# A change to a kernel

A Trainium2 kernel in raw Bass. Each change is traced through the code before it is run; then its result is given, and at the end why.

## The inputs

The reference program's inputs, by name, type and shape:

~~~text
x: float32 [12500, 160]
src: int32 [212500]
dst: int32 [212500]
edge_attr_3: float32 [212500, 3]
edge_attr_4: float32 [212500, 4]
edge_attr_64: float32 [212500, 64]
node_vec1: float32 [12500, 1]
L0_gnn_ln1_w0: float32 [64]
L0_gnn_ln1_b0: float32 [64]
L0_gnn_ln1_w1: float32 [32]
L0_gnn_ln2_w0: float32 [64]
L0_gnn_ln2_b0: float32 [64]
L0_gnn_ln2_w1: float32 [32]
L0_gnn_msrc_ws: float32 [64, 64]
L0_gnn_msrc_wv: float32 [32, 32]
L0_gnn_mdst_ws: float32 [64, 64]
L0_gnn_mdst_bs: float32 [64]
L0_gnn_mdst_wv: float32 [32, 32]
L0_gnn_rw1: float32 [64, 64]
L0_gnn_rb1: float32 [64]
L0_gnn_rg1: float32 [64]
L0_gnn_rbe1: float32 [64]
L0_gnn_rw2: float32 [64, 64]
L0_gnn_rb2: float32 [64]
L0_gnn_rg2: float32 [64]
L0_gnn_rbe2: float32 [64]
L0_gnn_rw3: float32 [64, 224]
L0_gnn_roff: float32 [224]
L0_gnn_lin_ws: float32 [96, 128]
L0_gnn_lin_bs: float32 [128]
L0_gnn_lin_wv: float32 [128, 32]
L0_gnn_alpha_dot: float32 [8, 8]
L0_gnn_proj_ws: float32 [64, 64]
L0_gnn_proj_bs: float32 [64]
L0_gnn_proj_wv: float32 [32, 32]
L0_gnn_f1_ws: float32 [64, 192]
L0_gnn_f1_bs: float32 [192]
L0_gnn_f1_wv: float32 [32, 64]
L0_gnn_f2_ws: float32 [128, 64]
L0_gnn_f2_bs: float32 [64]
L0_gnn_f2_wv: float32 [64, 32]
L1_gnn_lin1_ws: float32 [64, 64]
L1_gnn_lin1_wv: float32 [32, 32]
L1_gnn_fc_w1: float32 [64, 64]
L1_gnn_fc_w2: float32 [64, 224]
L1_gnn_sc_ws: float32 [64, 96]
L1_gnn_sc_wv: float32 [32, 32]
L1_gnn_lin2_ws: float32 [96, 96]
L1_gnn_lin2_wv: float32 [128, 32]
~~~

## The kernel

This version passes the check below. Parts that the changes do not touch are left out, as marked.

~~~python
from contextlib import ExitStack
import numpy as np
import concourse.bass as bass
from concourse import mybir
F32 = mybir.dt.float32
I32 = mybir.dt.int32
BF16 = mybir.dt.bfloat16
ALU = mybir.AluOpType
ACT = mybir.ActivationFunctionType
AX = mybir.AxisListType
P = 128
Q = 32
NODES, EDGES = 12500, 212500
S, V, D = 64, 32, 3
VD = V * D
# ... lines 16 to 18 left out
TILES = -(-EDGES // P)
BLOCKS = -(-NODES // P)
UNIT = 4
ITER = 2 * UNIT
ITERS = -(-(TILES + BLOCKS - 1) // ITER)
STEPS = ITERS * ITER
STEP_COLS = -(-(STEPS + 2 * ITER) // P)
TABLE = STEP_COLS * P
NB = 7
NODE_ITERS = BLOCKS // NB
assert NODE_ITERS * NB == BLOCKS
EPS = 1e-5
# ... lines 31 to 36 stand in the diff
PAIR_TABLE = PAIR_COLS * P
TABLES = "natural_log_exp_and_others"
SILU_TABLES = "silu_and_others"
KEYED = HEADS + 1
MSG = FEAT + HEADS
CHAN = 2 * S + VD + V + VD
CONV_ROW = S + 4 * V
REC = 6
AGG_A, AGG_B = S + VD + V + P, 2 * P
AGG = AGG_A + AGG_B
# ... lines 47 to 53 left out
class Arena:
# ... lines 55 to 58 left out
    def sb(self, name, shape, dt=F32):
        return self.ctx.enter_context(self.nc.sbuf_tensor(f"{self.tag}_{name}", shape, dt))
    def banks(self):
        return self.ctx.enter_context(self.nc.psum_tensor(f"{self.tag}_banks", [P, 8, 512], F32))
    def sem(self, name):
        self.sems.append(self.nc.alloc_semaphore(f"{self.tag}_{name}"))
        return self.sems[-1]
# ... lines 66 to 68 left out
class Chain:
    def __init__(self, engine, sem, turn=0, per=0):
        self.engine, self.sem, self.base, self.n, self.per = engine, sem, turn * per, 0, per
    def link(self, ins):
        self.n += 1
        ins.then_inc(self.sem, 1)
        self.engine.wait_ge(self.sem, self.base + self.n)
    def close(self):
        assert self.n == self.per, (self.n, self.per)
def hold(engine, passed, *waits):
    for s, value in waits:
        engine.wait_ge(s, value)
    engine.sem_inc(passed, 1)
def load_kron(eng, done, dst, row, col, w):
    k, m = w.shape
    for d in range(D):
        eng.dma_start(dst[row + d:row + D * k:D, col + d:col + D * m:D], w,
                      allow_slow_non_contiguous=True).then_inc(done, 16)
    return D * 16
def load_planes(eng, done, dst, col, w, planes):
    k, m = w.shape
    for n, d in enumerate(planes):
        eng.dma_start(dst[d:D * k:D, col + n * m:col + n * m + m], w).then_inc(done, 16)
    return len(planes) * 16
def row_of(v):
    return v.rearrange("(a n) -> a n", a=1)
def col_of(v):
# ... lines 96 to 102 stand in the diff
        bi = a.sb("bi", [P, 2, tiles], I32)
        bf = a.sb("bf", [P, 2, tiles])
        count = a.sb("count", [P, tiles])
        upto = a.sb("upto", [P, tiles])
        start = a.sb("start", [P, tiles])
        shift = a.sb("shift", [P, tiles])
        dshift = a.sb("dshift", [P, tiles])
        ones = a.sb("ones", [P, tiles])
# ... lines 111 to 118 stand in the diff
        with nc.Block() as block:
            @block.sync
            def _(sp):
                sp.dma_start(di[:, 0, :], spread(dst_first)).then_inc(loaded, 16)
                sp.dma_start(di[:, 1, :], spread(dst_last)).then_inc(loaded, 16)
                sp.wait_ge(table_done, 1)
                for n, where in enumerate((step_tile, step_block)):
                    sp.dma_start(where.rearrange("(c p) -> p c", p=P), ti[:, n, :],
                                 allow_slow_non_contiguous=True).then_inc(stored, 16)
                sp.dma_start(step_base.rearrange("(c p) -> p c", p=P), tf[:, 2, :],
                             allow_slow_non_contiguous=True).then_inc(stored, 16)
                sp.wait_ge(stored, 48)
            @block.gpsimd
            def _(pool):
                nc.gpsimd.iota(si[:, :], pattern=[[P, cols]], base=0, channel_multiplier=1).then_inc(numbered, 1)
            @block.vector
            def _(dve):
                v = nc.vector
                c = Chain(dve, counted)
                v.memset(ones[:, :], 1.0)
# ... lines 139 to 145 stand in the diff
                c.link(v.scalar_tensor_tensor(count[:, :], bf[:, 1, :], 1.0, bf[:, 0, :], ALU.add, ALU.subtract))
                c.link(v.tensor_tensor_scan(upto[:, :], ones[:, :], count[:, :], 0.0, ALU.mult, ALU.add))
                c.link(v.tensor_tensor(start[:, :], upto[:, :], count[:, :], ALU.subtract))
                c.link(v.tensor_tensor(shift[:, :], bf[:, 0, :], start[:, :], ALU.subtract))
                v.tensor_copy(dshift[:, 0:1], shift[:, 0:1])
# ... lines 151 to 164 stand in the diff
    c.link(v.tensor_scalar(mu[:, :], mu[:, :], -1.0 / S, None, ALU.mult))
    c.link(v.tensor_tensor(cs[:, :, 0:S], x[:, :, 0:S], bc(mu[:, :], 2, S), ALU.add))
    v.tensor_tensor(sq[:, :, 0:S], cs[:, :, 0:S], cs[:, :, 0:S], ALU.mult)
    c.link(v.tensor_tensor(sq[:, :, S:FEAT], x[:, :, S:FEAT], x[:, :, S:FEAT], ALU.mult))
    v.tensor_reduce(stat[:, 0, :], sq[:, :, 0:S], AX.X, ALU.add)
# ... lines 170 to 187 left out
        cols = slice(b % 4 * P, b % 4 * P + P)
        t.transpose(banks[0:VD, 2 + b // 4, cols], src[:, b, S:FEAT], ident[:, :])
        last = t.transpose(banks[0:S, b // 4, cols], src[:, b, 0:S], ident[:, :])
    return last
def turned(banks, rows, first):
    for n, cols in enumerate((4 * P, (NB - 4) * P)):
        yield banks[0:rows, first + n, 0:cols], slice(n * 4 * P, n * 4 * P + cols)
# ... lines 195 to 199 left out
def phase_nodes_in(nc, x, w, src_table, dst_feat):
    with ExitStack() as ctx:
# ... lines 202 to 219 left out
        (cleared, ident_ready, zeroed, weights, x_ready, summed, rooted, normed, turned_pe, turned_sb, mapped,
         dst_kept, src_kept, stored, dve_chain, act_chain, sp_passed) = (a.sem(n) for n in (
             "cleared", "ident_ready", "zeroed", "weights", "x_ready", "summed", "rooted", "normed", "turned_pe",
             "turned_sb", "mapped", "dst_kept", "src_kept", "stored", "dve_chain", "act_chain", "sp_passed"))
        xr = x.rearrange("(i j p) f -> i p j f", j=NB, p=P)
        tr = src_table.rearrange("(i j p) f -> i p j f", j=NB, p=P)
        with nc.Block() as block:
# ... lines 227 to 231 left out
            def _(sp):
# ... lines 233 to 244 left out
                with sp.Fori(0, NODE_ITERS) as i:
                    sp.dma_start(xb[:, :, :], xr[i]).then_inc(x_ready, 16)
                    hold(sp, sp_passed, (src_kept, i + 1))
                    sp.dma_start(tr[i], out[:, :, :]).then_inc(stored, 16)
                    hold(sp, sp_passed, (stored, 16 * i + 16))
            @block.vector
            def _(dve):
                v = nc.vector
                v.memset(dst_feat[:, BLOCKS, :], 0.0)
                with dve.Fori(0, NODE_ITERS) as i:
# ... lines 255 to 261 left out
                    for b in range(NB):
                        p = banks[:, (4 + b) % 8, :]
                        v.tensor_tensor(dst_feat[:, bass.ds(i * NB + b, 1), 0:S].rearrange("p a f -> p (a f)"),
                                        p[:, S:2 * S], bias[:, :], ALU.add)
                        last = v.tensor_copy(dst_feat[:, bass.ds(i * NB + b, 1), S:FEAT].rearrange("p a f -> p (a f)"),
# ... lines 267 to 303 left out
def phase_edges(nc, attention, x_table, esT, src_dst, geometry, step_tile, step_block, step_base, w,
# ... lines 305 to 313 left out
    with ExitStack() as ctx:
# ... lines 315 to 330 left out
        tiles_sb = a.sb("tiles_sb", [1, TABLE], I32)
        blocks_sb = a.sb("blocks_sb", [1, TABLE], I32)
# ... lines 333 to 335 left out
        idx = [a.sb(f"idx{h}", [P, UNIT, 2], I32) for h in range(2)]
# ... lines 337 to 357 left out
        names = ("cleared ident_ready zeroed weights prepared tables prep_chain es_landed x_done v_done sq_done "
                 "log_done rs_done xn_done z_done e_done u_done r_done h_done df_done rel_done oh_done "
                 "ohT_done oht_done val_done key_done gsq_done glen_done glog_done gr_done yx_done m_done madd_done w_done "
                 "wev_done p_done dot_done cross_done prod_done bt_done bev_done lin_done act_post ty_done "
                 "ea_done u2_done r2_done sl_done ad_done post_done agg_done acc_done first_ready sp_passed pool_passed").split()
        sem = {n: a.sem(n) for n in names}
        (cleared, ident_ready, zeroed, weights, prepared, tables, prep_chain, es_landed, x_done, v_done, sq_done,
         log_done, rs_done, xn_done, z_done, e_done, u_done, r_done, h_done, df_done, rel_done, oh_done,
         ohT_done, oht_done, val_done, key_done, gsq_done, glen_done, glog_done, gr_done, yx_done, m_done, madd_done, w_done,
         wev_done, p_done, dot_done, cross_done, prod_done, bt_done, bev_done, lin_done, act_post, ty_done,
         ea_done, u2_done, r2_done, sl_done, ad_done, post_done, agg_done, acc_done, first_ready, sp_passed, pool_passed) = (sem[n] for n in names)
        idx_landed = [a.sem(f"idx_landed{h}") for h in range(2)]
        geo_landed = [a.sem(f"geo_landed{h}") for h in range(2)]
        src_landed = [a.sem(f"src_landed{h}") for h in range(2)]
        msg_stored = [a.sem(f"msg_stored{h}") for h in range(2)]
        key_stored = [a.sem(f"key_stored{h}") for h in range(2)]
# ... lines 374 to 377 left out
        with nc.Block() as block:
            @block.sync
            def _(sp):
                def load(dst, source, slow=False):
                    sp.dma_start(dst, source, allow_slow_non_contiguous=slow).then_inc(weights, 16)
                    n_weights[0] += 16
                sp.dma_start(tiles_sb[:, :], row_of(step_tile)).then_inc(tables, 16)
                sp.dma_start(blocks_sb[:, :], row_of(step_block)).then_inc(tables, 16)
                sp.dma_start(base[:, :], spread(step_base)).then_inc(tables, 16)
                if attention:
                    for h in range(2):
                        sp.dma_start(dummy[:, 0:1], row_of(step_base)[:, 0:1]).then_inc(msg_stored[h], 16)
                        sp.wait_ge(msg_stored[h], 16)
                        sp.dma_start(dummy[:, 0:1], row_of(step_base)[:, 0:1]).then_inc(key_stored[h], 16)
# ... lines 392 to 394 left out
                for h in range(2):
                    r = slice(h * S, h * S + S)
                    load(w_last[r, :], w["w_last"])
                    for n in range(layers):
                        load(net[n][r, r], w["net"][n])
                    if attention:
                        for n in range(2):
                            for col, name in enumerate(("rb", "rg", "rbe")):
                                load(net_cols[r, n, col:col + 1], col_of(w[name][n]))
                if attention:
                    for n in range(2):
                        load(rb_rows[:, n, :], spread(w["rb"][n]))
                load(w_a[0:S, V:V + ls], w["lin_ws"][0:S, :])
                load(w_a[S:2 * S, 0:V], w["lin_wv"][0:S, :])
                load(w_b[VD:P, 0:ls], w["lin_ws"][S:S + V, :])
                n_weights[0] += load_kron(sp, weights, w_b, 0, ls, w["lin_wv"][S:S + V, :])
                n_weights[0] += load_kron(sp, weights, w_c, 0, 0, w["lin_wv"][S + V:S + 2 * V, :])
                if attention:
                    for part in range(3):
                        load(rows3[part * Q:part * Q + 1, 0, :], row_of(w["roff"]))
                        load(rows3[part * Q:part * Q + 1, 1, 0:2 * S], row_of(w["lin_bs"]))
                    load(adot[:, :], w["adot"].rearrange("h k -> (h k)").rearrange("(a n) -> a n", a=1).broadcast_to([P, S]))
                sp.wait_ge(tables, 48)
                sp.wait_ge(weights, n_weights[0])
                sp.sem_inc(first_ready, 1)
                def tile_of(step):
                    return sp.value_load(tiles_sb[0:1, bass.ds(step, 1)], min_val=0, max_val=TILES - 1)
                def load_es(j):
                    for u in range(ITER):
                        t = tile_of(ITER * j + u)
                        sp.dma_start(es[u // UNIT * S:u // UNIT * S + S, u % UNIT * P:u % UNIT * P + P],
                                     esT[bass.ds(t, 1), :, :].rearrange("a r p -> (a r) p")).then_inc(es_landed, 16)
# ... lines 427 to 438 left out
                def store(k, h):
                    hold(sp, sp_passed, (post_done, k + 1))
                    sp.dma_start(messages[:, bass.ds(UNIT * k, UNIT), :], msg[h][:, :, :]).then_inc(msg_stored[h], 16)
                    sp.dma_start(keyed[:, bass.ds(UNIT * k, UNIT), :], key[h][:, :, :]).then_inc(key_stored[h], 16)
# ... lines 443 to 448 left out
                with sp.Fori(0, ITERS) as i:
                    for h in range(2):
# ... lines 451 to 453 left out
                        load_half(k, h, wait_idx, lambda: hold(sp, sp_passed, (prod_done, k - 1)))
# ... lines 455 to 496 left out
            def _(pe):
# ... lines 498 to 508 left out
                def turn_onehot(k, h):
                    pe.wait_ge(oh_done, k + 1)
# ... lines 511 to 563 left out
                def aggregate(k, h):
                    pe.wait_ge(post_done, k + 1)
                    pe.wait_ge(acc_done, UNIT * k + 1)
# ... lines 567 to 605 left out
            def _(act):
# ... lines 607 to 645 left out
                def channels_out(k):
                    for c, rows in enumerate((P, P, VD)):
                        act.wait_ge(bt_done, 3 * k + c + 1)
                        s.activation(chT[0:rows, c, :], banks[0:rows, BT + c % 2, :], ACT.Copy).then_inc(bev_done, 1)
# ... lines 650 to 698 left out
            def _(dve):
# ... lines 700 to 729 left out
                else:
# ... lines 731 to 740 left out
                    v.memset(sums[:, :, :], 0.0).then_inc(acc_done, 1)
                v.memset(rowsum[:, :, :], 0.0).then_inc(prepared, 1)
                def one_hots(k, h, i):
# ... lines 744 to 746 left out
                    v.tensor_tensor(rel[:, :], dstf[:, :], base[:, bass.ds(UNIT * k, UNIT)], ALU.subtract).then_inc(rel_done, 1)
                    dve.wait_ge(rel_done, k + 1)
                    for u in range(UNIT):
                        last = v.tensor_scalar(onehot[h][:, u * P:u * P + P], number[:, :], rel[:, u:u + 1], None, ALU.is_equal)
                    last.then_inc(oh_done, 1)
                    if attention:
                        v.tensor_scalar(valid[:, 0, :], rel[:, :], 0.0, None, ALU.is_ge).then_inc(val_done, 1)
                        dve.wait_ge(val_done, 2 * k + 1)
                        v.scalar_tensor_tensor(valid[:, 1, :], rel[:, :], float(P - 1), valid[:, 0, :],
                                               ALU.is_le, ALU.mult).then_inc(val_done, 1)
# ... lines 757 to 796 left out
                def products(k, h):
# ... lines 798 to 802 left out
                    v.tensor_tensor(p0[:, :, :, :], mv, bc(y[:, :, 0:3], 2, V), ALU.mult).then_inc(p_done, 1)
                    v.tensor_tensor(p1[:, :, :, :], mv, bc(y[:, :, 1:4], 2, V), ALU.mult)
                    v.tensor_tensor(p2[:, :, :, :], mv, bc(y[:, :, 2:5], 2, V), ALU.mult).then_inc(p_done, 1)
                    dve.wait_ge(p_done, 2 * k + 2)
                    v.tensor_reduce(dot[:, :, :], p0[:, :, :, :], AX.X, ALU.add).then_inc(dot_done, 1)
                    dve.wait_ge(dot_done, k + 1)
# ... lines 809 to 860 left out
                def accumulate(k):
                    bs = [dve.value_load(blocks_sb[0:1, bass.ds(UNIT * k + u, 1)], min_val=0, max_val=BLOCKS)
                          for u in range(UNIT)]
                    for u in range(UNIT):
                        if u % 2 == 0:
                            dve.wait_ge(agg_done, 2 * k + u // 2 + 1)
                        at = sums[:, bass.ds(bs[u], 1), :].rearrange("p a f -> p (a f)")
                        dve.wait_ge(acc_done, UNIT * k + u + 1)
                        v.tensor_tensor(at, at, banks[:, (BM, BV)[u // 2], u % 2 * mcols:u % 2 * mcols + mcols],
                                        ALU.add).then_inc(acc_done, 1)
# ... lines 871 to 913 left out
def phase_softmax(nc, keyed):
    L = STEPS
    with ExitStack() as ctx:
# ... lines 917 to 922 left out
        run = a.sb("run", [P, HEADS, L])
# ... lines 924 to 928 left out
        (cleared, ident_ready, edge_set, loaded, chain, ends_ready, ends_turned, carried, enter_turned, shifted,
         exped, stored) = (a.sem(n) for n in (
             "cleared", "ident_ready", "edge_set", "loaded", "chain", "ends_ready", "ends_turned", "carried",
             "enter_turned", "shifted", "exped", "stored"))
        rows = keyed.rearrange("(q l) f -> q l f", l=L)
        with nc.Block() as block:
# ... lines 935 to 939 left out
            def _(sp):
                sp.dma_start(kd[:, :, :], rows).then_inc(loaded, 16)
# ... lines 942 to 947 left out
                sp.dma_start(rows, kd[:, :, :]).then_inc(stored, 16)
                sp.wait_ge(stored, 16)
# ... lines 950 to 1000 left out
def phase_attend(nc, messages, keyed, step_block, step_base, sums):
    BANK = 3
    with ExitStack() as ctx:
# ... lines 1004 to 1007 left out
        blocks_sb = a.sb("blocks_sb", [1, TABLE], I32)
# ... lines 1009 to 1013 left out
        (tables, numbered, rel_done, oh_done, wm_done, agg_done, acc_done, sp_passed) = (a.sem(n) for n in (
            "tables", "numbered", "rel_done", "oh_done", "wm_done", "agg_done", "acc_done", "sp_passed"))
        landed = [a.sem(f"landed{h}") for h in range(2)]
        view = keyed.rearrange("(s p) f -> p s f", p=P)
        with nc.Block() as block:
            @block.sync
            def _(sp):
                sp.dma_start(blocks_sb[:, :], row_of(step_block)).then_inc(tables, 16)
                sp.dma_start(base[:, :], spread(step_base)).then_inc(tables, 16)
                def load(j, h):
                    sp.dma_start(msg[h][:, :, :], messages[:, bass.ds(ITER * j, ITER), :]).then_inc(landed[h], 16)
                    sp.dma_start(kd[h][:, :, :], view[:, bass.ds(ITER * j, ITER), :]).then_inc(landed[h], 16)
# ... lines 1026 to 1054 left out
            def _(pe):
                t = nc.tensor
                def aggregate(j, h):
                    pe.wait_ge(oh_done, j + 1)
                    pe.wait_ge(wm_done, j + 1)
                    if not isinstance(j, int):
                        pe.wait_ge(acc_done, ITER * (j - 1))
# ... lines 1062 to 1071 left out
            def _(dve):
                v = nc.vector
                def one_hots(j, h, i):
# ... lines 1075 to 1077 left out
                    v.scalar_tensor_tensor(rel[h][:, :], kd[h][:, :, HEADS], -1.0, base[:, bass.ds(ITER * j, ITER)],
                                           ALU.add, ALU.subtract).then_inc(rel_done, 1)
                    dve.wait_ge(rel_done, j + 1)
                    for u in range(ITER):
                        last = v.tensor_scalar(onehot[h][:, u, :], number[:, :], rel[h][:, u:u + 1], None, ALU.is_equal)
                    last.then_inc(oh_done, 1)
                def accumulate(j, h):
                    dve.wait_ge(agg_done, j + 1)
                    for u in range(ITER):
                        b = dve.value_load(blocks_sb[0:1, bass.ds(ITER * j + u, 1)], min_val=0, max_val=BLOCKS)
                        at = sums[:, bass.ds(b, 1), :].rearrange("p a f -> p (a f)")
                        dve.wait_ge(acc_done, ITER * j + u + 1)
                        v.tensor_tensor(at, at, banks[:, 3 * h + u // BANK, u % BANK * MSG:u % BANK * MSG + MSG],
                                        ALU.add).then_inc(acc_done, 1)
                dve.wait_ge(tables, 32)
                dve.wait_ge(numbered, 1)
                v.memset(sums[:, :, :], 0.0).then_inc(acc_done, 1)
                one_hots(0, 0, 0)
                with dve.Fori(0, ITERS // 2 - 1) as i:
                    one_hots(2 * i + 1, 1, i)
                    accumulate(2 * i, 0)
                    one_hots(2 * i + 2, 0, i + 1)
                    accumulate(2 * i + 1, 1)
                one_hots(ITERS - 1, 1, ITERS // 2 - 1)
                accumulate(ITERS - 2, 0)
                accumulate(ITERS - 1, 1)
def phase_nodes_mid(nc, x, attr, w, w1, sums, x_mid, src_table):
# ... lines 1105 to 1107 left out
    with ExitStack() as ctx:
# ... lines 1109 to 1116 left out
        attr_sb = a.sb("attr_sb", [P, BLOCKS])
# ... lines 1118 to 1124 left out
        names = ("cleared ident_ready zeroed weights x_ready chain achain ns_done turned1 out1 projected summed rooted "
                 "normed turned2 out2 mapped ffs_done exped gated turned3 out3 mapped2 summed2 rooted2 xl_done turned4 "
                 "out4 mapped3 h_done stored sp_passed").split()
        sem = {n: a.sem(n) for n in names}
        xr, xo, tr = (q.rearrange("(i j p) f -> i p j f", j=NB, p=P) for q in (x, x_mid, src_table))
        q = lambda n: sem[n]
        wait = lambda e, n, i: e.wait_ge(sem[n], i + 1)
        def bank3(first, b, n=FEAT):
            return banks[:, (first + b // 3) % 8, b % 3 * n:b % 3 * n + n]
        def groups(first, per=3):
            for g in range(0, NB, per):
                yield (first + g // per) % 8, g, min(per, NB - g)
        with nc.Block() as block:
# ... lines 1138 to 1144 left out
            def _(sp):
# ... lines 1146 to 1165 left out
                with sp.Fori(0, NODE_ITERS) as i:
                    sp.dma_start(xb[:, :, :], xr[i]).then_inc(q("x_ready"), 16)
                    hold(sp, q("sp_passed"), (q("xl_done"), i + 1))
                    sp.dma_start(xo[i], out[:, :, :]).then_inc(q("stored"), 16)
                    hold(sp, q("sp_passed"), (q("h_done"), i + 1))
                    sp.dma_start(tr[i], ho[:, :, :]).then_inc(q("stored"), 16)
                    hold(sp, q("sp_passed"), (q("stored"), 32 * (i + 1)))
            @block.vector
            def _(dve):
                v = nc.vector
                dve.wait_ge(q("weights"), 16 * W)
                v.tensor_scalar(l1_s[:, :], l1_s[:, :], float(S) ** -0.5, None, ALU.mult)
                v.tensor_scalar(l1_v[:, :], l1_v[:, :], float(V) ** -0.5, None, ALU.mult)
                with dve.Fori(0, NODE_ITERS) as i:
                    c = Chain(dve, q("chain"), i, 22)
                    dve.wait_ge(q("x_ready"), 16 * (i + 1))
                    su = sums[:, bass.ds(i * NB, NB), :]
                    c.link(v.tensor_scalar(den[:, :, :], su[:, :, FEAT:MSG], 1e-12, None, ALU.add))
                    c.link(v.reciprocal(den[:, :, :], den[:, :, :]))
                    v.tensor_copy(at[:, :], attr_sb[:, bass.ds(i * NB, NB)])
# ... lines 1186 to 1233 left out
            def _(act):
# ... lines 1235 to 1244 left out
                with act.Fori(0, NODE_ITERS) as i:
# ... lines 1246 to 1258 left out
                    for first, dst, rows in ((0, sT, P), (2, vT, VD), (4, v2T, VD)):
                        for p, cols in turned(banks, rows, first):
                            last = s.activation(dst[0:rows, cols], p, ACT.Copy)
# ... lines 1262 to 1308 left out
def phase_conv(nc, x_table, esT, record, step_tile, step_block, step_base, w1, agg):
    T = 2 * PAIR_ITER
# ... lines 1311 to 1313 left out
    with ExitStack() as ctx:
# ... lines 1315 to 1318 left out
        tiles_sb, blocks_sb = a.sb("tiles_sb", [1, PAIR_TABLE], I32), a.sb("blocks_sb", [1, PAIR_TABLE], I32)
        base, keep = a.sb("base", [P, PAIR_TABLE]), a.sb("keep", [P, PAIR_TABLE])
        es = [a.sb(f"es{h}", [P, PAIR_ITER * P]) for h in range(2)]
        hid = [a.sb(f"hid{h}", [P, PAIR_ITER * P]) for h in range(2)]
        rec = [a.sb(f"rec{h}", [P, T, REC], I32) for h in range(2)]
        src = [a.sb(f"src{h}", [P, T, 2, CONV_ROW]) for h in range(2)]
        dstf, rel, keep4 = a.sb("dstf", [P, T]), a.sb("rel", [P, T]), [a.sb(f"keep4{h}", [P, PAIR_ITER]) for h in range(2)]
        onehot = [a.sb(f"onehot{h}", [P, T, P]) for h in range(2)]
# ... lines 1327 to 1339 stand in the diff
        geo = [r[:, :, 2:REC].bitcast(F32) for r in rec]
        pairs = esT.rearrange("(s u) r p -> s (u r) p", u=2)
        rows = agg.rearrange("(b p) f -> b p f", p=P)
        W = 2 * (1 + 4)
        with nc.Block() as block:
            @block.sync
            def _(sp):
# ... lines 1347 to 1353 stand in the diff
                    r = slice(h * S, h * S + S)
                    sp.dma_start(net[r, r], w1["fc_w1"]).then_inc(weights, 16)
                    sp.dma_start(w_last[r, 0:S], fc2[:, S:2 * S]).then_inc(weights, 16)
                    sp.dma_start(w_last[r, S:2 * S], fc2[:, 0:S]).then_inc(weights, 16)
# ... lines 1358 to 1365 stand in the diff
                            .then_inc(rec_landed[h], 16)
                        sp.dma_start(es[h][:, n * P:n * P + P],
                                     pairs[bass.ds(t, 1), :, :].rearrange("a r p -> (a r) p")).then_inc(es_landed[h], 16)
                load(0, 0)
                load(1, 1)
                with sp.Fori(0, PAIR_ITERS // 2) as i:
                    for h in range(2):
# ... lines 1373 to 1389 stand in the diff
                g.iota(number[:, :], pattern=[[1, P]], base=0, channel_multiplier=0,
                       allow_small_or_imprecise_dtypes=True).then_inc(numbered, 1)
                g.memset(net[:, :], 0.0).then_inc(zeroed, 1)
                def gather(h, turn):
                    hold(pool, pool_passed, (rec_landed[h], 16 * PAIR_ITER * (turn + 1)))
                    for u in range(T):
                        g.indirect_dma_start(out=src[h][:, u, 0, :], out_offset=None, in_=x_table[:, :],
                                             in_offset=bass.IndirectOffsetOnAxis(ap=rec[h][:, u, 0:1], axis=0))\
                            .then_inc(src_landed[h], 16)
                gather(0, 0)
                with pool.Fori(0, PAIR_ITERS // 2) as i:
                    for h in range(2):
                        it = 2 * i + h
                        pool.wait_ge(prod_done, PAIR_ITER * it + 1)
                        gather(1 - h, i + h)
                pool.wait_ge(src_landed[0], 16 * T * (PAIR_ITERS // 2 + 1))
                pool.wait_ge(src_landed[1], 16 * T * (PAIR_ITERS // 2))
            @block.tensor
            def _(pe):
                t = nc.tensor
                def net_map(it, h, turn):
                    pe.wait_ge(es_landed[h], 16 * PAIR_ITER * (turn + 1))
# ... lines 1412 to 1421 left out
                def aggregate(g, h, n, it):
                    first, second = BA + 2 * (n % 2), BA + 2 * (n % 2) + 1
                    pe.wait_ge(prod_done, g + 2)
                    pe.wait_ge(oh_done, it + 1)
                    pe.wait_ge(soh_done, it + 1)
                    pe.wait_ge(acc_done, 2 * g + 2)
# ... lines 1428 to 1441 left out
                pe.sem_inc(agg_done, 2)
# ... lines 1443 to 1445 left out
                with pe.Fori(0, PAIR_ITERS // 2) as i:
                    for h in range(2):
                        it = 2 * i + h
                        net_map(it + 1, 1 - h, i + h)
                        for n in range(PAIR_ITER):
                            g = PAIR_ITER * it + n
                            if n < PAIR_ITER - 1:
# ... lines 1453 to 1457 left out
            def _(act):
# ... lines 1459 to 1463 left out
                def scale_onehots(it, h):
                    act.wait_ge(oh_done, it + 1)
                    if not isinstance(it, int):
                        act.wait_ge(agg_done, 2 + 2 * PAIR_ITER * (it - 1))
# ... lines 1468 to 1471 left out
                    last.then_inc(soh_done, 1)
                def scale_sources(it, h, turn):
# ... lines 1474 to 1477 left out
                    last.then_inc(src0_done, 1)
# ... lines 1479 to 1481 left out
                with act.Fori(0, PAIR_ITERS // 2) as i:
# ... lines 1483 to 1488 left out
            def _(dve):
                v = nc.vector
                def one_hots(it, h, turn):
                    dve.wait_ge(rec_landed[h], 16 * PAIR_ITER * (turn + 1))
                    if not isinstance(it, int):
                        dve.wait_ge(agg_done, 2 + 2 * PAIR_ITER * (it - 1))
                        dve.wait_ge(soh_done, it)
                        dve.wait_ge(acc_done, 4 + 2 * PAIR_ITER * (it - 1))
                    v.tensor_copy(keep4[h][:, :], keep[:, bass.ds(PAIR_ITER * it, PAIR_ITER)])
                    v.tensor_copy(dstf[:, :], rec[h][:, :, 1]).then_inc(dst_done, 1)
                    dve.wait_ge(dst_done, it + 1)
                    v.tensor_tensor(rel[:, :].rearrange("p (s u) -> p s u", u=2), dstf[:, :].rearrange("p (s u) -> p s u", u=2),
                                    bc(base[:, bass.ds(PAIR_ITER * it, PAIR_ITER)], 2, 2), ALU.subtract).then_inc(rel_done, 1)
                    dve.wait_ge(rel_done, it + 1)
                    v.tensor_tensor(onehot[h][:, :, :], bc(number[:, :], 1, T), bc(rel[:, :], 2, P), ALU.is_equal)\
                        .then_inc(oh_done, 1)
                def dots(it, h, turn):
                    dve.wait_ge(src_landed[h], 16 * T * (turn + 1))
                    v.tensor_tensor(p0[:, :, :, :], src[h][:, :, 0, S:FEAT].rearrange("p u (d c) -> p u d c", d=D),
                                    bc(geo[h][:, :, 1:1 + D], 3, V), ALU.mult).then_inc(p_done, 1)
                    dve.wait_ge(p_done, it + 1)
                    v.tensor_tensor(dot[h][:, :, :], p0[:, :, 0, :], p0[:, :, 1, :], ALU.add).then_inc(half_done, 1)
                    dve.wait_ge(half_done, it + 1)
                    v.tensor_tensor(dot[h][:, :, :], dot[h][:, :, :], p0[:, :, 2, :], ALU.add).then_inc(dot_done, 1)
                def products(g, h, n, it):
# ... lines 1514 to 1516 left out
                    dve.wait_ge(src0_done, it + 1)
                    dve.wait_ge(dot_done, it + 1)
# ... lines 1519 to 1524 left out
                                    x[:, :, 1, S:FEAT].rearrange("p u (d c) -> p u d c", d=D), ALU.mult)
                    w5 = bc(w[:, :, 2 * S + 2 * V:WN], 2, 2)
                    for k in range(2):
                        v.tensor_tensor(out[:, :, 4 * V * k:4 * V * k + 2 * V].rearrange("p u (d c) -> p u d c", d=2), w5,
                                        x[:, :, 0, S + 2 * V * k:S + 2 * V * k + 2 * V].rearrange("p u (d c) -> p u d c", d=2),
# ... lines 1530 to 1539 stand in the diff
                                               ALU.mult, ALU.add).then_inc(acc_done, 1)
                dve.sem_inc(prod_done, 1)
# ... lines 1542 to 1549 stand in the diff
                v.tensor_scalar(w_last[:, 0:2 * S + V], w_last[:, 0:2 * S + V], f, None, ALU.mult)
                v.tensor_scalar(w_last[:, 2 * S + V:2 * S + 2 * V], w_last[:, 2 * S + V:2 * S + 2 * V], f * 3.0 ** -0.5, None, ALU.mult)
                v.tensor_scalar(w_last[:, 2 * S + 2 * V:WN], w_last[:, 2 * S + 2 * V:WN], f * 2.0 ** -0.5, None, ALU.mult)\
                    .then_inc(scaled_w, 1)
                dve.wait_ge(prep, 1)
                dve.wait_ge(numbered, 1)
# ... lines 1556 to 1558 left out
                with dve.Fori(0, PAIR_ITERS // 2) as i:
                    for h in range(2):
                        it = 2 * i + h
                        for n in range(PAIR_ITER):
                            g = PAIR_ITER * it + n
                            if n < PAIR_ITER - 1:
                                products(g + 1, h, n + 1, it)
                            else:
# ... lines 1567 to 1573 stand in the diff
    M = S + V + VD
    CHUNKS = ((0, S + 2 * V), (S + 2 * V, AGG_A - P), (AGG_A - P, AGG_A), (AGG_A, AGG_A + P), (AGG_A + P, AGG))
    PARTS = len(CHUNKS) + 2
    with ExitStack() as ctx:
        a = Arena(nc, ctx, "out")
        banks = a.banks()
# ... lines 1580 to 1582 left out
        attr_sb = a.sb("attr_sb", [P, BLOCKS])
        xb = [a.sb(f"xb{h}", [P, NB, FEAT]) for h in range(2)]
        ag = [a.sb(f"ag{h}", [P, NB, AGG]) for h in range(2)]
# ... lines 1586 to 1591 left out
        names = ("cleared ident_ready zeroed weights scaled chain achain turned_pe turned_sb mapped pre_done exped "
                 "summed rooted y_done sp_passed pe_passed").split()
        sem = {n: a.sem(n) for n in names}
        q = lambda n: sem[n]
        wait = lambda e, n, i: e.wait_ge(sem[n], i + 1)
        loaded = [a.sem(f"loaded{h}") for h in range(2)]
        stored = [a.sem(f"stored{h}") for h in range(2)]
        xr, yr, ar = (r.rearrange("(i j p) f -> i p j f", j=NB, p=P) for r in (x_mid, y, agg[0:BLOCKS * P, :]))
        W = 16 * (2 + D + 3 + 2 + 3 * D)
        with nc.Block() as block:
# ... lines 1602 to 1608 left out
            def _(sp):
                done = q("weights")
                def comp(k, rows, w, c):
                    sp.dma_start(big[k][rows[0]:rows[1], S + V + c:M:D], w, allow_slow_non_contiguous=True).then_inc(done, 16)
                def load(i, h):
                    sp.dma_start(xb[h][:, :, :], xr[i]).then_inc(loaded[h], 16)
                    sp.dma_start(ag[h][:, :, :], ar[i]).then_inc(loaded[h], 16)
                load(0, 0)
                load(1, 1)
# ... lines 1618 to 1637 left out
                for h in range(2):
                    sp.sem_inc(stored[h], 16)
                sp.wait_ge(done, W)
                def store(i, h):
                    hold(sp, q("sp_passed"), (q("y_done"), i + 1))
                    sp.dma_start(yr[i], yb[h][:, :, :]).then_inc(stored[h], 16)
                with sp.Fori(0, NODE_ITERS // 2 - 1) as i:
                    for h in range(2):
                        store(2 * i + h, h)
                        load(2 * i + 2 + h, h)
                for h in range(2):
                    store(NODE_ITERS - 2 + h, h)
                for h in range(2):
                    sp.wait_ge(stored[h], 16 * (NODE_ITERS // 2 + 1))
            @block.tensor
            def _(pe):
                t = nc.tensor
                def turn(i, h, turn_no):
                    pe.wait_ge(loaded[h], 32 * (turn_no + 1))
                    for c, (source, lo, hi) in enumerate([(ag[h], lo, hi) for lo, hi in CHUNKS] +
# ... lines 1658 to 1661 left out
                        hold(pe, q("pe_passed"), (q("turned_sb"), free + 3))
# ... lines 1663 to 1666 left out
                def maps(i):
                    pe.wait_ge(q("turned_sb"), PARTS * (i + 1) + 2)
                    pe.wait_ge(q("pre_done"), i + 1)
                    for b in range(NB):
                        out = banks[:, 4 + b // 2, b % 2 * M:b % 2 * M + M]
                        cols = slice(b * P, b * P + P)
                        def part(k, rows, w, lo, hi, start=False, stop=False):
                            return t.matmul(out[:, lo:hi], turnedT[0:rows, k, cols], w[:, :][:, lo:hi] if w in big else w[:, :],
# ... lines 1675 to 1682 left out
                pe.sem_inc(q("turned_sb"), 2)
# ... lines 1684 to 1695 left out
            def _(act):
                s = nc.scalar
                s.preload_act_table_set(TABLES)
                rows = [hi - lo for lo, hi in CHUNKS] + [S, VD]
                def turned_out(i, parts):
                    for c in parts:
                        act.wait_ge(q("turned_pe"), PARTS * i + c + 1)
                        for p, cols in turned(banks, rows[c], c % 2 * 2):
                            last = s.activation(turnedT[0:rows[c], c, cols], p, ACT.Copy)
# ... lines 1705 to 1722 left out
            def _(dve):
                v = nc.vector
                dve.wait_ge(q("weights"), W)
                f_s, f_v = 0.25 * float(S + V) ** -0.5, 0.25 * float(4 * V) ** -0.5
# ... lines 1727 to 1731 left out
                v.tensor_scalar(sc_s[:, :], sc_s[:, :], float(S) ** -0.5, None, ALU.mult)
                v.tensor_scalar(sc_v[:, :], sc_v[:, :], float(V) ** -0.5, None, ALU.mult).then_inc(q("scaled"), 1)
                dve.sem_inc(q("pre_done"), 1)
                def finish(i, h, turn_no):
                    c = Chain(dve, q("chain"), i, 10)
                    c.link(v.tensor_copy(at[:, :], attr_sb[:, bass.ds(i * NB, NB)]))
# ... lines 1738 to 1754 left out
                    dve.wait_ge(stored[h], 16 * (turn_no + 1))
# ... lines 1756 to 1764 left out
def build(nc, t, y):
    w = {n: t["L0_gnn_" + n] for n in L0}
    w1 = {n: t["L1_gnn_" + n] for n in L1}
    def scratch(name, shape, dt=F32):
        return nc.dram_tensor(name, shape, dt, kind="Internal").ap()
    step_tile, step_block = scratch("step_tile", (TABLE,), I32), scratch("step_block", (TABLE,), I32)
    step_base = scratch("step_base", (TABLE,))
    pair_tile, pair_block = scratch("pair_tile", (PAIR_TABLE,), I32), scratch("pair_block", (PAIR_TABLE,), I32)
# ... lines 1773 to 1783 stand in the diff
                    dict(net=[w["rw1"], w["rw2"]], w_last=w["rw3"], rb=[w["rb1"], w["rb2"]], rg=[w["rg1"], w["rg2"]],
                         rbe=[w["rbe1"], w["rbe2"]], roff=w["roff"], lin_ws=w["lin_ws"], lin_bs=w["lin_bs"],
                         lin_wv=w["lin_wv"], adot=w["alpha_dot"]),
                    dst_feat=dst_feat, messages=messages, keyed=keyed.rearrange("(s p) f -> p s f", p=P))
    phase_softmax(nc, keyed)
    with nc.sbuf_tensor("att_sums", [P, BLOCKS + 1, MSG], F32) as sums:
        phase_attend(nc, messages, keyed, step_block, step_base, sums)
        phase_nodes_mid(nc, t["x"], t["attr"], w, w1, sums, x_mid, conv_table)
    phase_conv(nc, conv_table, t["esT"], t["conv_rec"], pair_tile, pair_block, pair_base, w1, agg)
    phase_nodes_out(nc, x_mid, t["attr"], w1, agg, y)
def kernel(**inputs):
    import concourse.bacc as bacc
    from concourse.bass_utils import run_bass_kernel_spmd
    def padded(a, rows, fill=0):
        a = np.ascontiguousarray(a)
        out = np.full((rows,) + a.shape[1:], fill, a.dtype)
        out[:a.shape[0]] = a
        return out
    E, N, E2 = TILES * P, BLOCKS * P, 2 * PAIRS * P
# ... lines 1803 to 1805 left out
    record = np.concatenate([src2[:, None], dst2[:, None], attr4], axis=1).reshape(PAIRS, 2, P, REC)
    arrays = {
        "x": padded(inputs["x"], N),
        "attr": np.ascontiguousarray(padded(inputs["node_vec1"], N).reshape(BLOCKS, P).T),
        "src_dst": np.ascontiguousarray(np.stack([src, dst], axis=1)).reshape(TILES, P, 2),
        "dst_first": np.ascontiguousarray(dst[0::P]),
        "dst_last": np.ascontiguousarray(dst[P - 1::P]),
        "pair_first": np.ascontiguousarray(dst2[0::2 * P]),
        "pair_last": np.ascontiguousarray(dst2[2 * P - 1::2 * P]),
        "conv_rec": np.ascontiguousarray(record.transpose(0, 2, 1, 3)),
        "esT": np.ascontiguousarray(padded(inputs["edge_attr_64"], E2).reshape(2 * PAIRS, P, S).transpose(0, 2, 1)),
        "edge_vec": padded(inputs["edge_attr_3"], E).reshape(TILES, P, D),
# ... lines 1818 to 1827 left out
~~~

## The check

Each version is built for the chip and then run in the instruction-level simulator with its race detector on. The run must end, and the outputs must be finite and agree with the reference within bounds. A version can fail by a data race, a semaphore race, a deadlock, NaN or inf, wrong values, a read of memory that it has not written, or a refusal by the build. The simulator fills memory that was never written with NaN and refuses most reads of bytes that still belong to an earlier tile.

## Change 1, to the kernel above

~~~diff
--- before.py
+++ after.py
@@ -31,6 +31,7 @@
 BIG = 1e30
 PAIRS = -(-TILES // 2)
 PAIR_ITER = 4
+RING = 4
 PAIR_ITERS = 2 * (-(-(PAIRS + BLOCKS - 1) // (2 * PAIR_ITER)))
 PAIR_STEPS = PAIR_ITERS * PAIR_ITER
 PAIR_COLS = -(-(PAIR_STEPS + 2 * PAIR_ITER) // P)
@@ -96,7 +97,7 @@
     return v.rearrange("(n a) -> n a", a=1)
 def spread(v, n=P):
     return row_of(v).broadcast_to([n, v.shape[0]])
-def phase_steps(nc, tag, tiles, cols, cover, dst_first, dst_last, step_tile, step_block, step_base):
+def phase_steps(nc, tag, tiles, cols, spare, dst_first, dst_last, step_tile, step_block, step_base):
     with ExitStack() as ctx:
         a = Arena(nc, ctx, tag)
         di = a.sb("di", [P, 2, tiles], I32)
@@ -111,8 +112,9 @@
         junk = a.sb("junk", [P, 2, tiles])
         si = a.sb("si", [P, cols], I32)
         sf = a.sb("sf", [P, cols])
-        acc = a.sb("acc", [P, 2, cols])
-        tf = a.sb("tf", [P, 3, cols])
+        acc = a.sb("acc", [P, 3, cols])
+        tf = a.sb("tf", [P, 4, cols])
+        sf1, si4 = a.sb("sf1", [P, cols]), a.sb("si4", [P, cols], I32)
         ti = a.sb("ti", [P, 2, cols], I32)
         loaded, numbered, counted, table_done, stored = (
             a.sem(n) for n in ("loaded", "numbered", "counted", "table_done", "stored"))
@@ -139,7 +141,7 @@
                 dve.wait_ge(loaded, 32)
                 c.link(v.tensor_scalar(bi[:, :, :], di[:, :, :], 7, None, ALU.arith_shift_right))
                 c.link(v.tensor_copy(bf[:, :, :], bi[:, :, :]))
-                if cover:
+                if spare:
                     v.memset(bf[:, 1, tiles - 1:tiles], float(BLOCKS - 1))
                     c.link(v.memset(bf[:, 0, 0:1], 0.0))
                     c.link(v.scalar_tensor_tensor(bf[:, 0, 1:], bf[:, 1, :tiles - 1], 1.0, bf[:, 0, 1:], ALU.add, ALU.min))
@@ -151,14 +153,29 @@
                 c.link(v.tensor_tensor(dshift[:, 1:], shift[:, 1:], shift[:, :tiles - 1], ALU.subtract))
                 dve.wait_ge(numbered, 1)
                 c.link(v.tensor_copy(sf[:, :], si[:, :]))
+                if spare:
+                    c.link(v.tensor_scalar(sf1[:, :], sf[:, :], 1.0, None, ALU.add))
+                    c.link(v.tensor_scalar(si4[:, :], si[:, :], spare - 1, None, ALU.bitwise_and))
                 for col in range(cols):
                     for n, what in enumerate((ones, dshift)):
                         c.link(v.scalar_tensor_tensor(junk[:, n, :], start[:, :], sf[:, col:col + 1], what[:, :],
                                                       ALU.is_le, ALU.mult, accum_out=acc[:, n, col:col + 1]))
+                    if spare:
+                        c.link(v.scalar_tensor_tensor(junk[:, 0, :], start[:, :], sf1[:, col:col + 1], dshift[:, :],
+                                                      ALU.is_le, ALU.mult, accum_out=acc[:, 2, col:col + 1]))
                 c.link(v.tensor_scalar(tf[:, 0, :], acc[:, 0, :], -1.0, None, ALU.add))
                 c.link(v.tensor_tensor(tf[:, 1, :], acc[:, 1, :], sf[:, :], ALU.add))
                 c.link(v.tensor_scalar(tf[:, 1, :], tf[:, 1, :], float(BLOCKS), None, ALU.min))
                 c.link(v.tensor_scalar(tf[:, 2, :], tf[:, 1, :], float(P), None, ALU.mult))
+                if spare:
+                    c.link(v.tensor_tensor(acc[:, 2, :], acc[:, 2, :], sf1[:, :], ALU.add))
+                    c.link(v.tensor_tensor(acc[:, 2, :], acc[:, 2, :], tf[:, 1, :], ALU.subtract))
+                    c.link(v.tensor_scalar(acc[:, 2, :], acc[:, 2, :], 0.0, None, ALU.is_equal))
+                    c.link(v.tensor_copy(tf[:, 3, :], si4[:, :]))
+                    c.link(v.tensor_scalar(tf[:, 3, :], tf[:, 3, :], float(BLOCKS), None, ALU.add))
+                    c.link(v.tensor_tensor(tf[:, 3, :], tf[:, 3, :], tf[:, 1, :], ALU.subtract))
+                    c.link(v.tensor_tensor(tf[:, 3, :], tf[:, 3, :], acc[:, 2, :], ALU.mult))
+                    c.link(v.tensor_tensor(tf[:, 1, :], tf[:, 1, :], tf[:, 3, :], ALU.add))
                 v.tensor_copy(ti[:, :, :], tf[:, 0:2, :]).then_inc(table_done, 1)
 def eq_norm_sums(v, c, x, mu, cs, sq, stat):
     c.link(v.tensor_reduce(mu[:, :], x[:, :, 0:S], AX.X, ALU.add))
@@ -1327,13 +1344,14 @@
         scaled = [a.sb(f"scaled{h}", [P, T, D, P]) for h in range(2)]
         p0, dot = a.sb("p0", [P, T, D, V]), [a.sb(f"dot{h}", [P, T, V]) for h in range(2)]
         prod = [a.sb(f"prod{h}", [P, 2, O_S2 + V]) for h in range(2)]
-        acc = [a.sb(f"acc{h}", [P, AGG]) for h in range(2)]
+        acc = [a.sb(f"acc{r}", [P, AGG]) for r in range(RING)]
         (zeroed, numbered, tables, weights, scaled_w, prep, x_done, hid_done, w_done, prod_done, agg_done, acc_done,
-         oh_done, soh_done, src0_done, dot_done, dst_done, rel_done, p_done, half_done, stored, sp_passed, pool_passed) = (
+         oh_done, soh_done, src0_done, dot_done, dst_done, rel_done, p_done, half_done, sp_passed, pool_passed) = (
             a.sem(n) for n in ("zeroed", "numbered", "tables", "weights", "scaled_w", "prep", "x_done", "hid_done",
                                "w_done", "prod_done", "agg_done", "acc_done", "oh_done", "soh_done", "src0_done",
-                               "dot_done", "dst_done", "rel_done", "p_done", "half_done", "stored", "sp_passed",
+                               "dot_done", "dst_done", "rel_done", "p_done", "half_done", "sp_passed",
                                "pool_passed"))
+        stored = [a.sem(f"stored{r}") for r in range(RING)]
         es_landed = [a.sem(f"es_landed{h}") for h in range(2)]
         rec_landed = [a.sem(f"rec_landed{h}") for h in range(2)]
         src_landed = [a.sem(f"src_landed{h}") for h in range(2)]
@@ -1347,7 +1365,8 @@
                 sp.dma_start(tiles_sb[:, :], row_of(step_tile)).then_inc(tables, 16)
                 sp.dma_start(blocks_sb[:, :], row_of(step_block)).then_inc(tables, 16)
                 sp.dma_start(base[:, :], spread(step_base)).then_inc(tables, 16)
-                sp.sem_inc(stored, 32)
+                for q in stored:
+                    sp.sem_inc(q, 16)
                 sp.wait_ge(zeroed, 1)
                 fc2 = w1["fc_w2"]
                 for h in range(2):
@@ -1358,8 +1377,8 @@
                     sp.dma_start(w_last[r, 2 * S:2 * S + V], fc2[:, 2 * S:2 * S + V]).then_inc(weights, 16)
                     sp.dma_start(w_last[r, 2 * S + V:WN], fc2[:, 2 * S + V:WN]).then_inc(weights, 16)
                 sp.wait_ge(tables, 48)
-                def load(it, h):
-                    for n in range(PAIR_ITER):
+                def load(it, h, parts=range(PAIR_ITER)):
+                    for n in parts:
                         t = sp.value_load(tiles_sb[0:1, bass.ds(PAIR_ITER * it + n, 1)], min_val=0, max_val=PAIRS - 1)
                         sp.dma_start(rec[h][:, 2 * n:2 * n + 2, :],
                                      record[bass.ds(t, 1), :, :, :].rearrange("a p u c -> (a p) u c"))\
@@ -1373,17 +1392,19 @@
                         it = 2 * i + h
                         hold(sp, sp_passed, (x_done, it + 1), (soh_done, it + 1), (src0_done, it + 1), (dot_done, it + 1),
                              (src_landed[h], 16 * T * (i + 1)))
-                        load(it + 2, h)
                         for n in range(PAIR_ITER):
+                            load(it + 2, h, (n,))
                             g = PAIR_ITER * it + n
-                            b = sp.value_load(blocks_sb[0:1, bass.ds(g, 1)], min_val=0, max_val=BLOCKS)
-                            hold(sp, sp_passed, (acc_done, 4 + 2 * (g + 1)), (stored, 32 + 16 * g))
-                            sp.dma_start(rows[bass.ds(b, 1), :, :].rearrange("a p f -> (a p) f"), acc[n % 2][:, :])\
-                                .then_inc(stored, 16)
+                            b = sp.value_load(blocks_sb[0:1, bass.ds(g, 1)], min_val=0, max_val=BLOCKS + RING - 1)
+                            hold(sp, sp_passed, (stored[n], 16 * (it + 1)))
+                            hold(sp, sp_passed, (acc_done, 4 + 2 * (g + 1)))
+                            sp.dma_start(rows[bass.ds(b, 1), :, :].rearrange("a p f -> (a p) f"), acc[n][:, :])\
+                                .then_inc(stored[n], 16)
                 for h in range(2):
                     sp.wait_ge(es_landed[h], 16 * PAIR_ITER * (PAIR_ITERS // 2 + 1))
                     sp.wait_ge(rec_landed[h], 16 * PAIR_ITER * (PAIR_ITERS // 2 + 1))
-                sp.wait_ge(stored, 32 + 16 * PAIR_STEPS)
+                for q in stored:
+                    sp.wait_ge(q, 16 * (PAIR_ITERS + 1))
             @block.gpsimd
             def _(pool):
                 g = nc.gpsimd
@@ -1530,10 +1551,10 @@
                                         ALU.mult)
                     v.tensor_tensor(out[:, :, O_S2:O_S2 + V], w[:, :, 2 * S + V:2 * S + 2 * V], dot[h][:, us, :], ALU.mult)\
                         .then_inc(prod_done, 1)
-                def accumulate(g, h, n):
-                    dve.wait_ge(stored, 16 + 16 * g)
+                def accumulate(g, h, n, it):
+                    dve.wait_ge(stored[n], 16 * (it + 1))
                     dve.wait_ge(acc_done, 4 + 2 * g)
-                    old, new, k = acc[1 - n % 2], acc[n % 2], keep4[h][:, n:n + 1]
+                    old, new, k = acc[(n - 1) % RING], acc[n], keep4[h][:, n:n + 1]
                     for part, (lo, hi) in enumerate(((0, AGG_A), (AGG_A, AGG))):
                         dve.wait_ge(agg_done, 2 + 2 * g + part + 1)
                         v.scalar_tensor_tensor(new[:, lo:hi], old[:, lo:hi], k, banks[:, BA + 2 * (n % 2) + part, 0:hi - lo],
@@ -1542,8 +1563,7 @@
                 dve.wait_ge(tables, 48)
                 v.tensor_tensor(keep[:, 1:], base[:, 1:], base[:, 0:PAIR_TABLE - 1], ALU.is_equal)
                 v.memset(keep[:, 0:1], 0.0).then_inc(prep, 1)
-                for q in acc:
-                    v.memset(q[:, :], 0.0).then_inc(acc_done, 2)
+                v.memset(acc[RING - 1][:, :], 0.0).then_inc(acc_done, 4)
                 dve.wait_ge(weights, 16 * W)
                 f = float(S) ** -0.5
                 v.tensor_scalar(net[:, :], net[:, :], f, None, ALU.mult)
@@ -1567,7 +1587,7 @@
                                 products(g + 1, 1 - h, 0, it + 1)
                             if n == 0:
                                 one_hots(it + 1, 1 - h, i + h)
-                            accumulate(g, h, n)
+                            accumulate(g, h, n, it)
                             if n == 2:
                                 dots(it + 1, 1 - h, i + h)
 def phase_nodes_out(nc, x_mid, attr, w1, agg, y):
@@ -1773,11 +1793,11 @@
     pair_base = scratch("pair_base", (PAIR_TABLE,))
     src_table, x_mid = (scratch(n, (BLOCKS * P, FEAT)) for n in ("src_table", "x_mid"))
     conv_table = scratch("conv_table", (BLOCKS * P, CONV_ROW))
-    agg = scratch("agg", ((BLOCKS + 1) * P, AGG))
+    agg = scratch("agg", ((BLOCKS + RING) * P, AGG))
     messages = scratch("messages", (P, STEPS, FEAT))
     keyed = scratch("keyed", (STEPS * P, KEYED))
-    phase_steps(nc, "steps", TILES, STEP_COLS, False, t["dst_first"], t["dst_last"], step_tile, step_block, step_base)
-    phase_steps(nc, "pairs", PAIRS, PAIR_COLS, True, t["pair_first"], t["pair_last"], pair_tile, pair_block, pair_base)
+    phase_steps(nc, "steps", TILES, STEP_COLS, 0, t["dst_first"], t["dst_last"], step_tile, step_block, step_base)
+    phase_steps(nc, "pairs", PAIRS, PAIR_COLS, RING, t["pair_first"], t["pair_last"], pair_tile, pair_block, pair_base)
     with nc.sbuf_tensor("dst_feat", [P, BLOCKS + 1, FEAT], F32) as dst_feat:
         phase_nodes_in(nc, t["x"], w, src_table, dst_feat)
         phase_edges(nc, True, src_table, t["esT"], t["src_dst"], t["edge_vec"], step_tile, step_block, step_base,
~~~

### Trace

1. Hunks in order:
- `RING = 4` is new.
- `phase_steps` takes `spare` in place of `cover`. `acc` grows to 3 planes and `tf` to 4, and `sf1` and `si4` are new.
- The step table gets a third accumulated sum, and its block entry is sent to a spare row.
- In `phase_conv`, `acc` becomes four buffers and `stored` becomes four semaphores, each primed with 16.
- `load` takes `parts`. SP interleaves one load part with each store.
- The store uses `acc[n]`, `stored[n]` and a row up to `BLOCKS + RING - 1`, and the final waits change.
- `accumulate` gets `it`. One memset of `acc[3]` increments `acc_done` by 4.
- `agg` grows to `(BLOCKS + RING) * P` rows, and the two calls pass 0 and RING.

2. Constants. TILES = 1661, PAIRS = 831, BLOCKS = 98. PAIR_ITERS = 2*ceil(928/8) = 232 and PAIR_STEPS = 928. PAIR_COLS = ceil(936/128) = 8, so PAIR_TABLE = 1024. The highest index read in `tiles_sb` is 4*233+3 = 935, inside 1024.

3. New operands in `phase_steps`. `sf1` is written from `sf` under `c.link`, and `si4` from `si` after `numbered`. Both outputs and the AND input are SBUF. `bitwise_and` runs on int32 with immediate 3, and the Trainium skill's page on DVE scalar operands and raw-bit mode says logical operations on raw bits are exact. The mask keeps the low two bits of the step. `acc[:, 2, col]` is filled for every column before `acc[:, 2, :] + sf1` reads it. Each new operation except the last `ti` copy is linked, so no same-engine read-after-write is open. With `spare` 0, plane 2 of `acc` and plane 3 of `tf` are neither written nor read, since `ti` copies only `tf[:, 0:2, :]`. This closes.

4. Does the table give the intended row? `tf[1]` at step s is the clamped block and `acc[2]` is the unclamped block at s+1. When they are equal the step is not its block's last, and the entry becomes tf1 + (BLOCKS + (s&3) - tf1), a spare row from 98 to 101. When they differ the real row stays. The cover lines make the block sequence rise without gaps, so each real row has one writer. `tf[2]`, which feeds `step_base` and `keep`, is formed before `tf[1]` is changed, so `keep` still follows the true block. The values are small integers and exact in fp32. The rows fit `agg` with 102 blocks, and `ar` reads only blocks 0 to 97.

5. Trips of the ring. Each `stored[n]` starts at 16 through `sp.sem_inc(q, 16)`.
- At it = 0, both `accumulate` and the store need 16, which is met. The store lifts it to 32.
- At it = 1, `accumulate(g=4)` writes `acc[0]` after `stored[0] >= 32`, so the DMA of g = 0 has read its buffer in full.
- At it = 100, both need 1616, which is 16 + 16*100.
- At it = 231, both need 3712. The end wait is 16*233 = 3728.
Only one store per semaphore is in flight, so no increment can fill in for another.

6. Is `acc[3]` enough to initialise? g = 0 reads `acc[(0-1)%4]` = `acc[3]` after `acc_done >= 4`. The memset delivers 4 and precedes it. `acc[0]` is written at g = 0 and read at g = 1, and so on; `acc[3]` is next written at g = 3 and read at g = 4. DVE's read of `old` beside the DMA's read of `old` is two reads. The store at g waits for 4+2(g+1), both parts done. PE's `acc_done >= 2g+2` equals 4+2(g-2)+2, so the bank pair n%2 has been drained by g-2. The first two trips pass on the memset. No unwritten bytes are read.

7. Can the later load parts close a cycle? In iteration it, part n = 3 of load it+2 comes after the store of g = 4it+2, and so after `accumulate(4it+2)`. The consumers of load it+2 that wait for it directly are `one_hots(it+2)`, reached by DVE only in iteration it+1, `net_map(it+2)` on PE at the start of iteration it+1, and the pool gather after `prod_done >= 4(it+1)+1`. None of these stands before `accumulate(4it+2)` on its own engine. At it = 0, loads 0 and 1 are already issued in full. Overwriting `rec[h]` and `es[h]` is still guarded by the same hold, now issued earlier relative to the load. The landed totals stay 4 parts of 16 per turn. No cycle appears in the printed lines.

8. Space. AGG = 320 + 256 = 576 floats, 2304 bytes; two more buffers add 4608 bytes. Large printed buffers are tables 16384, `es` and `hid` 8192, `src` 24576, `onehot` 8192, `scaled` 24576, `acc` 9216 and `p0` with `dot` 5120. That is about 94 KiB, far below 208 KiB, with the weight, product and a few other buffers besides. The semaphore count grows by 3.

9. Are DRAM writes ordered? Within slot n, the store at g+4 waits for `stored[n]` of g, so spare row 98+n has serial writers. Between slots the targets must differ, because the Trainium skill's DMA page says two DMAs on one queue are not ordered. Real rows have one writer each, by step 4. Question: what about steps past the last real one? There the raw block is 98, 99 and on, `tf[1]` is clamped to 98, and the next raw value is 99 or more. `is_equal` gives 0, so the entry stays 98 for every slot. Row 98 is also slot 0's spare row. Two such stores in different slots would have no wait between them, a write-write race in DRAM.

10. Do such steps exist? The real count is the sum of last - first + 1 over pairs. When neighbours share a block this totals 831+98-1 = 928, exactly PAIR_STEPS, and no trailing step exists. Each block change falling exactly on a 256-edge boundary removes one step. With one removed, step 927 (slot 3) writes row 98 while step 924 (slot 0) may also write it; 927 waits on slot 3's store of 923 and not on 924. With exactly 17 edges on every node, a block holds 2176 = 8.5*256 edges, so 48 changes would align and steps 880 to 927 would race for certain. With irregular sorted destinations, each of 97 changes aligns with chance about 1/256, so none aligns about two times in three. The lines that build `dst` are left out, so this stays conditional on the data.

11. With no aligned change, step 927 is the last of block 97. Its next raw value is 98, unlike 97, so row 97 is stored; the spare writes stay in their own slots.

12. Weighing. Buffer reuse, counts, initial values and progress all close. The riskiest access is the store to `rows[bass.ds(b, 1)]` with four in flight. Its slots are separated by `si & 3` and `stored[n]`, except for clamped trailing steps, which PAIR_STEPS = 928 leaves out when no block change meets a pair edge. A pass is somewhat more likely, with a DRAM data race as the rival.

Verdict before the run: it passes the check (chance of passing: 60 in 100).

### Result

The version failed with a data race.

~~~text
RaceCondition: Single-core race (core 0)
WRITE(agg) without proper synchronization with prior op WRITE(agg) that updates conv_stored0 to 3728, but this WRITE only waited on conv_stored0 >= 3712 since its last clear or decrement (455 increments before that are not counted). Both are SDMA packets (numbered per (queue, engine) ring, over the whole run, in the order their producers registered them): prior is packets on HWDGE queue of SP (qSPDynamicHW) engines 0,1,2,3,4,5,6,7,8,9,10,11,12,13,14,15 (#9607 on engine 0); current is packets on HWDGE queue of SP (qSPDynamicHW) engines 0,1,2,3,4,5,6,7,8,9,10,11,12,13,14,15 (#9616 on engine 0):  [cut]
Prior Instruction I-4646 :  SP DMACopy out=[dt.float32@agg_set:R[SP_tmp_4644][[576, 128], [1, 576]], R64[SP_bcreg1_lo:SP_bcreg1_hi]] in=[dt.float32@conv_acc0_set:[[576, 128], [1, 576]], R64[SP_bcreg1_lo:SP_bcreg1_hi]] queue=qSPDynamicHW mode=Copy oob_is_err=True cce_op=AluOpType.bypass single_packet=False ant_dge_precooked=True  update:S[conv_stored0]+=16
Current Instruction I-4805 :  SP DMACopy out=[dt.float32@agg_set:R[SP_tmp_4803][[576, 128], [1, 576]], R64[SP_bcreg1_lo:SP_bcreg1_hi]] in=[dt.float32@conv_acc3_set:[[576, 128], [1, 576]], R64[SP_bcreg1_lo:SP_bcreg1_hi]] queue=qSPDynamicHW mode=Copy oob_is_err=True cce_op=AluOpType.bypass single_packet=False ant_dge_precooked=True  update:S[conv_stored3]+=16
~~~

## Trying a fix

Steps 9 and 10 found this fault: `conv_stored0` reaching 3728 belongs to step 924's store from `conv_acc0`; the current write, step 927's from `conv_acc3`, waited only for 3712. Clamping the next-step block as `tf[:, 1, :]` is clamped sends trailing steps to their slot's spare row.

~~~diff
--- before.py
+++ after.py
@@ -170,4 +170,5 @@
                 if spare:
                     c.link(v.tensor_tensor(acc[:, 2, :], acc[:, 2, :], sf1[:, :], ALU.add))
+                    c.link(v.tensor_scalar(acc[:, 2, :], acc[:, 2, :], float(BLOCKS), None, ALU.min))
                     c.link(v.tensor_tensor(acc[:, 2, :], acc[:, 2, :], tf[:, 1, :], ALU.subtract))
                     c.link(v.tensor_scalar(acc[:, 2, :], acc[:, 2, :], 0.0, None, ALU.is_equal))
~~~

At step 927 both clamped values become 98, `is_equal` gives 1, and the entry becomes 98 + 3 = 101, written only by slot 3. The last step of block 97 still compares 97 with 98 and keeps its real row. The added operation is linked, needs no space, and leaves `tf[:, 2, :]` alone. The reported store is the phase's last, so a hidden fault would have to lie in the output values or a later phase; a pass is very likely. Chance of passing: 93 in 100.

The patched version passed the check.

The run confirms that the clamp removes the reported race and that nothing behind it fails the check; the patched version was not run on a chip. It cures the fault, because the trailing step gets another row and no wait between stores is added. The four stores in flight, the spare rows and the interleaved loads of the change all stay. No other printed place needs the same clamp.

## Why change 1 failed

Writes to the same bytes by two DMAs need a completion wait between them. The Trainium skill's DMA page says DMAs on one queue are not ordered, so the overlap is possible on a chip. The code reads only `agg[0:BLOCKS * P, :]`, the rows of blocks 0 to 97, so outputs would not change (not run).

The earlier kernel held each store for `(stored, 32 + 16 * g)`, which serialised all of them.

The trace in hindsight. Steps 9 and 10 found the fault exactly; the error came in step 12. It weighed the trailing step as the less likely case, from step 10's guess that "none aligns about two times in three". That rested on random destinations, which nothing printed establishes.

The printed code already showed that PAIR_STEPS = 928 is only the upper count: 831 pairs plus 97 block changes inside pairs. A single change falling on a pair edge leaves step 927 over. The report at slot 3, with none earlier at slots 1 or 2, makes exactly one trailing step likely.

The counts of steps 2, 5 and 8 hold on recount, the final wait of 3728 and the 94 KiB sum included.

To carry over. When a change replaces one serial store order by a ring of slots with spare rows, check that padding steps past the last real one also get their slot's own row, or wait for the other slots' stores to the row they share. Where values past a bound are meant to compare equal, a clamp on one side of the equality test is needed on the other side too.
